# A change to a kernel

A Trainium2 kernel in raw Bass. Each change is traced through the code before it is run; then its result is given, and at the end why.

## The inputs

From the reference program:

~~~python
kernel_name = 'mk_seq_postln_d2_jaxref_r8_3ea232'
~~~

The reference program's inputs, by name, type and shape:

~~~text
L0_attn_x: float32 [4, 512, 256]
L0_attn_wq: float32 [256, 256]
L0_attn_wk: float32 [256, 64]
L0_attn_wv: float32 [256, 64]
L0_attn_wo: float32 [256, 256]
L0_attn_sink: float32 [1, 16, 1, 1]
L0_ffn_w_gate: int8 [256, 1024]
L0_ffn_w_up: int8 [256, 1024]
L0_ffn_w_down: int8 [1024, 256]
L0_ffn_s_gate: float32 [1024]
L0_ffn_s_up: float32 [1024]
L0_ffn_s_down: float32 [256]
L1_attn_w_qkv: float32 [768, 256]
L1_attn_b_qkv: float32 [768]
L1_attn_w_out: float32 [256, 256]
L1_attn_b_out: float32 [256]
L1_ffn_gate_w: float32 [16, 256]
L1_ffn_w1: bfloat16 [16, 176, 256]
L1_ffn_w2: bfloat16 [16, 256, 176]
L1_ffn_w3: bfloat16 [16, 176, 256]
L1_ffn_sw1: bfloat16 [352, 256]
L1_ffn_sw2: bfloat16 [256, 352]
L1_ffn_sw3: bfloat16 [352, 256]
~~~

## The kernel

This version passes the check below. Parts that the changes do not touch are left out, as marked.

~~~python
import numpy as np
import concourse.bass as bass
from concourse import mybir
from contextlib import ExitStack
F32, F32R, BF16 = mybir.dt.float32, mybir.dt.float32r, mybir.dt.bfloat16
I8, I32, U32 = mybir.dt.int8, mybir.dt.int32, mybir.dt.uint32
ALU = mybir.AluOpType
ACT = mybir.ActivationFunctionType
AX = mybir.AxisListType
P = 128
B, T, C = 4, 512, 256
NT, KC = T // P, C // P
H, HD = 16, 16
KVH0 = 4
HALF_WINDOW = 64
NG, GH = 4, 4
# ... lines 17 to 20 left out
E, I = 16, 176
# ... lines 22 to 24 left out
TOK = B * T
# ... lines 26 to 31 stand in the diff
STACK = 64
# ... lines 33 to 37 left out
    lo, hi = max(0, kt * P - HALF_WINDOW), min(T, (kt + 1) * P + HALF_WINDOW)
# ... lines 39 to 57 left out
MAX_HEADS = tuple([min(GH, 512 // query_tile_keys(l, t)[1]) for t in range(NT)] for l in (0, 1))
# ... lines 59 to 64 stand in the diff
    def at(self, turn, n):
        return self.sem, turn * self.per + (n + self.before + self.primed)
PEELED = 7
STEPS = 8
STEP_TURNS = (NS - PEELED) // STEPS
# ... lines 70 to 88 left out
def build(nc, x, wqkv0, wo0, sink, w_gate, w_up, w_down, s_gate, s_up, s_down,
# ... lines 90 to 92 left out
    def sb(name, shape, dt=F32):
        return scope[-1].enter_context(nc.sbuf_tensor(name, shape, dt))
    def signal(name, per, primed=0):
        return Signal(ctx.enter_context(nc.semaphore(name)), per, primed)
# ... lines 97 to 104 stand in the diff
        ident_r = sb("ident_r", [P, P], F32R)
# ... lines 106 to 113 left out
        neg_half = sb("neg_half", [P, 1])
# ... lines 115 to 127 stand in the diff
        ones_r = sb("ones_r", [P, P], F32R)
        xT = sb("xT", [P, 2, KC, T], F32R)
        y_tmp = sb("y_tmp", [P, 2, C])
        gw_raw = sb("gw_raw", [P, KC, E])
        gw_s = sb("gw_s", [P, 2, KC, E], F32R)
# ... lines 133 to 182 left out
        phase1.close()
# ... lines 184 to 211 stand in the diff
        act_a = sb("act_a", [P, 2, I])
        h_sb = sb("h_sb", [P, 2, I])
        hT = sb("hT", [IH, 2, 2, 2, P], F32R)
        ys_sb = sb("ys_sb", [P, 4, C])
        diag_w = sb("diag_w", [P, TT, 2, P])
        y_row = sb("y_row", [P, 8], U32)
        shift2 = sb("shift2", [P, TT])
        mv2 = sb("mv2", [P, TT, 2])
        stats2 = sb("stats2", [P, TT, 6])
        rstd2 = sb("rstd2", [P, TT])
# ... lines 222 to 244 left out
        SPLITS = ("o0", "x1", "x2", "o1")
        tr, hi, lo = (dict(zip(SPLITS, staged(n, *[NT] * len(SPLITS)))) for n in ("tr", "hi", "lo"))
# ... lines 247 to 262 left out
        var_done, rstd_done = (staged(n, NT, NT, NT) for n in ("var", "rstd"))
        rstd_put = staged("rstd_put", 2 * NT, 2 * NT, 2 * NT)
        normed = [signal(f"normed{i}", NT) for i in range(3)]
        gated, upped, silued, fused, f_hi, f_lo = (signal(s, NI) for s in ("gated", "upped", "silued", "fused", "f_hi", "f_lo"))
        down = signal("down", NT)
        logits, logit_kept = signal("logits", 1), signal("logit_kept", 1)
        DVE_STEPS = 7 * NT
        dve_step = signal("dve_step", DVE_STEPS)
        zero_x = signal("zero_x", 0)
# ... lines 272 to 280 stand in the diff
            "xg_tr", "xg_hi", "xg_lo", "sh_up", "sh_silu", "sh_h", "sh_htr", "sh_hhi", "sh_hlo", "sh_down", "sh_y"))
        xs_in = [signal(f"xs_in{r}", 0) for r in range(4)]
        ys_kept = [signal(f"ys_kept{r}", 0) for r in range(4)]
        xs_tr, xs_hi, xs_lo, e_up, e_silu, e_h, e_htr, e_hhi, e_hlo, e_down, e_y = (
            signal(n, 0) for n in ("xs_tr", "xs_hi", "xs_lo", "e_up", "e_silu", "e_h", "e_htr", "e_hhi", "e_hlo", "e_down", "e_y"))
        dst_put = signal("dst_put", 0)
        diag_put = signal("diag_put", 0)
# ... lines 288 to 291 left out
        tok_in = signal("tok_in", 0)
        back = w13_sb[:].rearrange("p e k n -> p (e k n)")[:, 0:TT * 2 * C].bitcast(F32).rearrange("p (t k c) -> p t k c", t=TT, k=2)
        block = ctx.enter_context(nc.Block())
        @block.sync
# ... lines 296 to 301 stand in the diff
            def batch(b, last):
                for l in (0, 1):
                    for g in range(NG):
                        sp.wait_ge(*sh_out[l].at(b, g + 1))
# ... lines 306 to 308 left out
                    if l == 0 and not last:
                        sp.wait_ge(*x0_in.at(b, 16))
                        sp.dma_start(x_all[:, (b + 1) * NT:(b + 2) * NT, 0:C], x_tiles[b + 1]).then_inc(x0_in.sem, 16)
# ... lines 312 to 319 stand in the diff
            batch(B - 1, True)
            def load(q, r):
# ... lines 322 to 329 stand in the diff
                for r in range(4):
                    load(m * 4 + (4 + r), r)
            for q in range(4 + (NS - 4) // 4 * 4, NS):
# ... lines 333 to 343 left out
        def _(pool):
            n_made = [0]
            def then(ins):
                n_made[0] += 1
# ... lines 348 to 354 stand in the diff
            then(pool.memset(ident[:], 0.0))
            then(pool.affine_select(out=ident[:], in_=ident[:], compare_op=ALU.not_equal, fill=1.0, base=0,
                                    pattern=[[-1, P]], channel_multiplier=1))
            then(pool.memset(ident_b[:], 0.0))
            then(pool.affine_select(out=ident_b[:], in_=ident_b[:], compare_op=ALU.not_equal, fill=1.0, base=0,
                                    pattern=[[-1, P]], channel_multiplier=1))
# ... lines 361 to 381 left out
            def rest_of_constants():
                then(pool.memset(causal_q[:], 0.0))
                then(pool.affine_select(out=causal_q[:], in_=causal_q[:], compare_op=ALU.is_ge, fill=MASKED, base=0,
                                        pattern=[[-1, P]], channel_multiplier=1))
                then(pool.memset(q_st[1][:].bitcast(F32), 0.0))
                then(pool.memset(v_aug[1][:], 0.0))
# ... lines 388 to 395 stand in the diff
                then(pool.affine_select(out=tri[:], in_=tri[:], compare_op=ALU.is_ge, fill=1.0, base=0,
                                        pattern=[[-1, P]], channel_multiplier=1))
                then(pool.iota(iota_s[:], pattern=[[P, NS]], base=0, channel_multiplier=0,
                               allow_small_or_imprecise_dtypes=True))
# ... lines 400 to 424 left out
            def project_rest(b, t):
# ... lines 426 to 430 left out
                pool.tensor_tensor(out=rot_c[:, 0:nh * HD].rearrange("p (h d) -> p h d", d=HD),
                                   in0=qkv_tile(0, t)[:, 0:nh * HD].rearrange("p (h d) -> p h d", d=HD),
                                   in1=cos, op=ALU.mult).then_inc(cosd.sem, 1)
# ... lines 434 to 436 left out
# ... lines 437 to 442 stand in the diff
                        pool.wait_ge(*var_done[i].at(b, t + 1))
                        pool.tensor_scalar(out=rstd[:, t:t + 1], in0=mv[:, t, 1:2], scalar1=EPS, scalar2=None,
                                           op0=ALU.add).then_inc(rstd_put[i].sem, 1)
# ... lines 446 to 449 left out
# ... lines 450 to 455 stand in the diff
# ... lines 456 to 489 left out
# ... lines 490 to 502 stand in the diff
                                        in_=ys_sb[:, r, :], in_offset=None).then_inc(ys_kept[r].sem, 16)
            for q in range(3):
                store(q, q)
            for m in range((NS - 3) // 4):
# ... lines 507 to 513 left out
        def _(act):
# ... lines 515 to 521 left out
            def load_table(i, func):
                act.activation(table_out[:, i:i + 1], table_in[:], func)
            act.wait_ge(start_dve.sem, 1)
            load_table(3, ACT.Exp)
            for row in (0, 32):
                act.dma_start(bias_raw[row:row + 1, 0:3 * C], b_qkv.unsqueeze(0)).then_inc(bias_in.sem, 16)
                act.dma_start(bias_raw[row:row + 1, 3 * C:4 * C], b_out.unsqueeze(0)).then_inc(bias_in.sem, 16)
            act.wait_ge(w_in[0].sem, 16)
            act.activation(wqkv_s[0][:, 0, :, :], w_raw[0][:], ACT.Copy).then_inc(w_hi.sem, 1)
            def split_hi(b, n, t, bank0=6):
                act.wait_ge(*tr[n].at(b, t + 1))
# ... lines 533 to 541 stand in the diff
                if 1 <= k <= NT:
                    act.wait_ge(*qkv[0].at(b, k))
                    act.activation(qkv_tile(0, k - 1), ps[:, 2, 0:NQKV[0]], ACT.Copy).then_inc(qkv_out.sem, 1)
# ... lines 545 to 572 left out
            def batch(b, last):
# ... lines 574 to 583 left out
                def attention(l):
# ... lines 585 to 607 left out
                    for s in range(NG + 2):
# ... lines 609 to 613 left out
                        if l == 0 and s < 2 and b >= 1:
# ... lines 615 to 621 stand in the diff
# ... lines 622 to 682 left out
# ... lines 683 to 701 stand in the diff
                    act.wait_ge(sh_up.sem, u + 1)
                    act.activation(act_a[:, u % 2, :], ps[:, u % 2, 0:I], ACT.Silu).then_inc(sh_silu.sem, 1)
                if u >= 1:
                    act.wait_ge(sh_htr.sem, u)
# ... lines 706 to 717 stand in the diff
                                   ACT.Copy).then_inc(xs_hi.sem, 1)
                if on(1):
                    act.wait_ge(e_up.sem, q)
                    act.activation(act_a[:, (r - 1) % 2, :], ps[:, (r - 1) % 2, 0:I], ACT.Silu).then_inc(e_silu.sem, 1)
# ... lines 722 to 737 left out
        def _(dve):
# ... lines 739 to 748 left out
            def split_lo(b, n, t, bank0=6):
                dve.wait_ge(*hi[n].at(b, t + 1))
                dve.tensor_tensor(out=xT[:, 1, :, t * P:(t + 1) * P],
                                  in0=ps[:, bank0 + t % 2, 0:C].rearrange("p (k q) -> p k q", k=KC),
                                  in1=xT[:, 0, :, t * P:(t + 1) * P].bitcast(F32),
                                  op=ALU.subtract).then_inc(lo[n].sem, 1)
# ... lines 755 to 802 left out
            def k_copy(b, l, t):
                n_blk = (KVH0, PAIRS)[l]
                dve.wait_ge(*k_tr[l].at(b, t + 1))
# ... lines 806 to 811 stand in the diff
                if k >= 2:
                    rope(b, 0, k - 2)
            def batch(b, last):
                steps = [0]
                def then(ins, carrier=False):
                    steps[0] += 1
                    ins.then_inc(dve_step.sem, 1)
                    dve.wait_ge(*dve_step.at(b, steps[0]))
                    if carrier:
                        dve.memset(carry[:, 0:1], 0.0)
# ... lines 822 to 891 left out
                for m in range(NI):
                    dve.wait_ge(*silued.at(b, m + 1))
                    dve.wait_ge(*upped.at(b, m + 1))
                    if m >= 2:
# ... lines 896 to 901 stand in the diff
# ... lines 902 to 906 left out
            dve.wait_ge(made.sem, MADE_EARLY)
# ... lines 908 to 911 left out
# ... lines 912 to 975 stand in the diff
                    dve.wait_ge(sh_silu.sem, u + 1)
                    dve.tensor_tensor(out=h_sb[:, u % 2, :], in0=ps[:, u % 2, I:2 * I], in1=act_a[:, u % 2, :],
                                      op=ALU.mult).then_inc(sh_h.sem, 1)
                if 1 <= u <= U:
# ... lines 980 to 983 left out
                if u >= 3 and u % 2 == 1:
                    t = (u - 3) // 2
                    dve.wait_ge(sh_down.sem, t + 1)
                    dve.tensor_tensor(out=y_all[:, t, :], in0=ps[:, 5 + t % 2, 0:C], in1=x_all[:, t, 0:C],
                                      op=ALU.add).then_inc(sh_y.sem, 1)
            def vector_step(q, r, on, before):
                if on(0):
                    dve.wait_ge(xs_hi.sem, q + 1)
                    dve.tensor_tensor(out=xsT[:, r % 2, 1, :, :], in0=ps[:, 3 + r % 2, 0:C].rearrange("p (k n) -> p k n", k=KC),
                                      in1=xsT[:, r % 2, 0, :, :].bitcast(F32), op=ALU.subtract).then_inc(xs_lo.sem, 1)
                    dve.scalar_tensor_tensor(out=y_row[:, q % 8:q % 8 + 1], in0=xs_sb[:, r, C + 1:C + 2], scalar=owner_f[:, q:q + 1],
                                             in1=xs_sb[:, r, C:C + 1], op0=ALU.not_equal, op1=ALU.add).then_inc(dst_put.sem, 1)
                if on(1):
                    dve.wait_ge(e_silu.sem, q)
                    dve.tensor_tensor(out=h_sb[:, (r - 1) % 2, :], in0=ps[:, (r - 1) % 2, I:2 * I], in1=act_a[:, (r - 1) % 2, :],
                                      op=ALU.mult).then_inc(e_h.sem, 1)
                if on(2):
                    dve.wait_ge(e_hhi.sem, q - 1)
                    dve.tensor_tensor(out=hT[:, (r - 2) % 2, 1, :, :], in0=ps[0:IH, 5 + (r - 2) % 2, 0:2 * P].rearrange("p (k n) -> p k n", k=2),
                                      in1=hT[:, (r - 2) % 2, 0, :, :].bitcast(F32), op=ALU.subtract).then_inc(e_hlo.sem, 1)
# ... lines 1004 to 1025 left out
        def _(pe):
# ... lines 1027 to 1048 left out
            def head_step(b, k):
                if k < NT:
                    split_tr(b, "x0", x_all[:, b * NT:(b + 1) * NT, :], x0_in.at(b, 16), k, bank0=0)
                if 1 <= k <= NT:
                    pe.wait_ge(*lo["x0"].at(b, k))
                    if k >= 2:
                        pe.wait_ge(*qkv_out.at(b, k - 1))
# ... lines 1056 to 1068 stand in the diff
                if t >= 1:
# ... lines 1070 to 1086 left out
            def batch(b, last):
# ... lines 1088 to 1261 left out
                for m in range(2, NI):
                    for w, bank0, sig, free in ((wg_sb, 0, gated, silued), (wu_sb, 2, upped, fused)):
                        pe.wait_ge(*free.at(b, m - 1))
                        for part in (0, 1):
                            for k in range(KC):
# ... lines 1267 to 1272 stand in the diff
                            pe.wait_ge(*f_lo.at(b, m + 1))
                        for part in (0, 1):
# ... lines 1275 to 1280 stand in the diff
            keep_clock(7, IDLE_LOAD)
# ... lines 1282 to 1286 left out
            pe.wait_ge(made.sem, MADE_EARLY)
            for t in range(NT):
                stack_tr(0, 0, t)
                keep_clock(7, IDLE_IN_STACK)
# ... lines 1291 to 1317 stand in the diff
                    for k in range(KC):
                        ins = pe.matmul(ps[:, u % 2, 0:2 * I], xgT[:, part, k, t % 4 * P:(t % 4 + 1) * P],
                                        w13_sb[:, E + u % 2, k, :], start=(part + k == 0), stop=(part == 1 and k == KC - 1))
# ... lines 1321 to 1328 left out
            def sh_downward(u):
# ... lines 1330 to 1336 left out
                                        start=(u % 2 + part + k == 0), stop=(u % 2 + part + k == 3))
# ... lines 1338 to 1343 stand in the diff
                    sh_upward(u)
                if 1 <= u <= U:
# ... lines 1346 to 1364 left out
            def tensor_step(q, r, on, before):
# ... lines 1366 to 1390 left out
                if on(3):
# ... lines 1392 to 1395 left out
                    for part in (0, 1):
                        for k in (0, 1):
                            ins = pe.matmul(ps[:, (2, 7)[(r - 3) % 2], 0:C], hT[:, (r - 3) % 2, part, k, :], w2_sb[:, bass.ds(e, 1), k, :],
# ... lines 1399 to 1405 stand in the diff
            run_steps(pe, tensor_step)
            pe.wait_ge(diag_put.sem, 2 * TT)
            pe.wait_ge(e_y.sem, NS)
            for t in range(TT):
                if t >= 8:
                    pe.wait_ge(y_norm.sem, t - 7)
                pe.matmul(ps[:, t % 8, 0:C], ident[:], y_all[:, t, :], start=True, stop=False)
                if t % NT == 0:
# ... lines 1414 to 1420 stand in the diff
    g = {n: np.asarray(v) for n, v in inputs.items()}
# ... lines 1422 to 1448 left out
~~~

## The check

Each version is built for the chip and then run in the instruction-level simulator with its race detector on. The run must end, and the outputs must be finite and agree with the reference within bounds. A version can fail by a data race, a semaphore race, a deadlock, NaN or inf, wrong values, a read of memory that it has not written, or a refusal by the build. The simulator fills memory that was never written with NaN and refuses most reads of bytes that still belong to an earlier tile. The race detector takes semaphore waits and drains, with what follows from them, as order. Queue order serves between TensorE's matmuls and transposes, except in the row-tile case below; on another engine it does not order a compute instruction's write after an earlier compute instruction's read, whatever the distance. It also counts as data races, when nothing orders them, two engines on one PSUM bank and 32-partition quadrant, reads included; two matmuls from different row tiles of one tiling mode into one bank and quadrant; and two Pool instructions in which different Q7 cores both read or both write the same 16 partitions, the cores being counted from each operand's start partition. A wait on an engine's compute instruction covers its earlier compute instructions. Most reads of SBUF or PSUM bytes last written under another tensor's name are refused, padding included.

## Change 1, to the kernel above

~~~diff
--- before.py
+++ after.py
@@ -26,6 +26,8 @@
 CX = C + 2
 TT = B * NT
 NS = (2 * TOK + E * (P - 1)) // P
+X3_AT, ROUTER_AT, CHOICE_AT, COUNT_AT, PLACE_AT = (1, 2), 3, 4, 5, 8
+ROUTER_JOB = 4 + NT
 EPS = 1e-5
 SCALE = HD ** -0.5
 MASKED = -1e30
@@ -59,6 +61,14 @@
 MAX_ITEMS = tuple([(t, j) for t in range(NT) for j in range(GH // MAX_HEADS[l][t])] for l in (0, 1))
 SUM_BANKS = ((0, 1, 2, 3), (4, 5, 2, 3), (0, 1, 5, 7))
 K_BANK = (4, 6)
+def in_job(t):
+    return t + (0 if t < 3 else NT if t == 3 else NT + 1)
+def x3_job(t):
+    return 3 + t
+def turned_jobs(job):
+    return job + 1 - (job > ROUTER_JOB)
+def job_bank(job):
+    return (2, 7)[job % 2]
 class Signal:
     def __init__(self, sem, per, primed=0, before=0):
         self.sem, self.per, self.primed, self.before = sem, per, primed, before
@@ -97,8 +107,8 @@
     def staged(name, *raises):
         sem = ctx.enter_context(nc.semaphore(name))
         return [Signal(sem, sum(raises), 0, sum(raises[:i])) for i in range(len(raises))]
-    xs_dram = nc.dram_tensor("slot_x", (NS * P, CX), F32, kind="Internal").ap()
-    ys_dram = nc.dram_tensor("token_y", (2 * TOK + 2 * NS * P, C), F32, kind="Internal").ap()
+    xs_dram = nc.dram_tensor("slot_x", (E * TOK, CX), F32, kind="Internal").ap()
+    ys_dram = nc.dram_tensor("token_y", (2 * TOK + 2 * E * P, C), F32, kind="Internal").ap()
     with ctx:
         ps = ctx.enter_context(nc.psum_tensor("ps", [P, 8, 512], F32))
         ident = sb("ident", [P, P])
@@ -115,13 +125,25 @@
         sink4 = sb("sink4", [P, H])
         iota_e = sb("iota_e", [P, E])
         zeros = sb("zeros", [P, C])
-        empty = sb("empty", [P, NS, 2])
+        empty = sb("empty", [P, E, 2])
         tri = sb("tri", [P, P], BF16)
         ones_b = sb("ones_b", [P, P], BF16)
-        scan_keep = sb("scan_keep", [P, E, TT])
+        region = sb("region", [P, E])
+        score = sb("score", [P, NT, E])
+        top8 = sb("top8", [P, NT, 8])
+        idx8 = sb("idx8", [P, NT, 8], U32)
+        idxf = sb("idxf", [P, NT, 2])
+        tsum = sb("tsum", [P, NT])
+        hot = sb("hot", [P, NT, 2, E])
+        chosen = sb("chosen", [P, NT, E], BF16)
+        chosen_sum = sb("chosen_sum", [P, B - 1, E], BF16)
+        sum_f = sb("sum_f", [P, E])
+        pos = sb("pos", [P, NT, E])
+        slot_f = sb("slot_f", [P, NT, 2])
+        slot = sb("slot", [P, TT, 2], U32)
+        topw_all = sb("topw_all", [P, TT, 2])
         ones_e = sb("ones_e", [P, E])
         iota_s = sb("iota_s", [P, NS])
-        logit_all = sb("logit_all", [P, TT, E])
         x_all = sb("x_all", [P, TT, CX])
         wo1_s = sb("wo1_s", [P, 2, KC, C], F32R)
         bout_r = sb("bout_r", [P, C], F32R)
@@ -184,28 +206,21 @@
         phase2 = ExitStack()
         scope.append(phase2)
         w13_sb = sb("w13_sb", [P, NE, KC, 2 * I], F32R)
-        score = sb("score", [P, TT, E])
-        top8 = sb("top8", [P, TT, 8])
-        idx8 = sb("idx8", [P, TT, 8], U32)
-        idxf = sb("idxf", [P, TT, 2])
-        tsum = sb("tsum", [P, TT])
-        topw_all = sb("topw_all", [P, TT, 2])
-        slot_f = sb("slot_f", [P, TT, 2])
-        slot = sb("slot", [P, TT, 2], U32)
         w2_sb = sb("w2_sb", [IH, NE, 2, C], F32R)
         y_all = sb("y_all", [P, TT, C])
-        hot_all = sb("hot_all", [P, TT, 2, E])
-        chosen = sb("chosen", [P, TT, E], BF16)
-        tile_tot = sb("tile_tot", [P, E, TT])
-        tile_inc = sb("tile_inc", [P, E, TT])
+        count = sb("count", [P, E])
+        beyond = sb("beyond", [P, E])
+        jump = sb("jump", [P, E])
         n_int = sb("n_int", [P, E], I32)
         room = sb("room", [P, E])
         room_inc = sb("room_inc", [P, E])
-        pos = sb("pos", [P, TT, E])
-        pos_hot = sb("pos_hot", [P, TT, 2, E])
         past = sb("past", [P, NS, E])
         owner_f = sb("owner_f", [P, NS])
         owner = sb("owner", [P, NS], I32)
+        past_rows = sb("past_rows", [P, NS, E])
+        row_f = sb("row_f", [P, NS])
+        last_f = sb("last_f", [P, NS])
+        row = sb("row", [P, NS], I32)
         xgT = sb("xgT", [P, 2, KC, T], F32R)
         xs_sb = sb("xs_sb", [P, 4, CX])
         xsT = sb("xsT", [P, 2, 2, KC, P], F32R)
@@ -272,9 +287,8 @@
         shared_in = signal("shared_in", 0)
         w13_in, w2_in, gw_in = signal("w13_in", 0), signal("w2_in", 0), signal("gw_in", 0)
         gw_split = signal("gw_split", 0)
-        exp_l = signal("exp_l", 0)
-        counted, place = signal("counted", 0), signal("place", 0)
-        slotted, owned = signal("slotted", 0), signal("owned", 0)
+        chosen_put, counted, slotted = signal("chosen_put", 1), signal("counted", 1), signal("slotted", 1)
+        place, owned = signal("place", 0), signal("owned", 0)
         scattered = signal("scattered", 0)
         U = SHARED * TT
         xg_tr, xg_hi, xg_lo, sh_up, sh_silu, sh_h, sh_htr, sh_hhi, sh_hlo, sh_down, sh_y = (signal(n, 0) for n in (
@@ -296,6 +310,7 @@
         def _(sp):
             raw = (wqkv0, wo0, wqkv1, wo1)
             x_tiles = x.rearrange("b (t p) c -> b p t c", p=P)
+            first_rows = xs_dram.rearrange("(e r) c -> r e c", r=TOK)[0:P]
             sp.dma_start(x_all[:, 0:NT, 0:C], x_tiles[0]).then_inc(x0_in.sem, 16)
             for i in range(1, 4):
                 sp.dma_start(w_raw[i][:], raw[i].rearrange("(k p) n -> p k n", p=P)).then_inc(w_in[i].sem, 16)
@@ -312,8 +327,8 @@
                     if l == 0 and b == 0:
                         sp.wait_ge(start_dve.sem, 1)
                         sp.wait_ge(empty_in.sem, 1)
-                        sp.dma_start(xs_dram.rearrange("(s p) c -> p s c", p=P)[:, :, C:CX], empty[:]).then_inc(zero_x.sem, 16)
-                        sp.dma_start(xs_dram.rearrange("(s p) c -> p s c", p=P)[:, :, 0:C], zeros[:].unsqueeze(1).to_broadcast([P, NS, C])
+                        sp.dma_start(first_rows[:, :, C:CX], empty[:]).then_inc(zero_x.sem, 16)
+                        sp.dma_start(first_rows[:, :, 0:C], zeros[:].unsqueeze(1).to_broadcast([P, E, C])
                                      ).then_inc(zero_x.sem, 16)
             for b in range(B - 1):
                 batch(b, False)
@@ -322,8 +337,10 @@
                 if not (isinstance(q, int) and q < 4):
                     sp.wait_ge(xs_tr.sem, q - 3)
                     sp.wait_ge(dst_put.sem, q - 3)
-                sp.dma_start(xs_sb[:, r, :], xs_dram.rearrange("(s p) c -> s p c", p=P)[q]).then_inc(xs_in[r].sem, 16)
+                first = sp.value_load(row[0:1, q:q + 1], min_val=0, max_val=E * TOK - P)
+                sp.dma_start(xs_sb[:, r, :], xs_dram[bass.ds(first, P), :]).then_inc(xs_in[r].sem, 16)
             sp.wait_ge(scattered.sem, 16 * 2 * TT)
+            sp.wait_ge(owned.sem, 2)
             for q in range(4):
                 load(q, q)
             for m in range((NS - 4) // 4):
@@ -348,7 +365,7 @@
                 ins.then_inc(made.sem, 1)
                 pool.wait_ge(made.sem, n_made[0])
             pool.wait_ge(start_dve.sem, 1)
-            pool.iota(empty[:, :, 0], pattern=[[2 * P, NS]], base=2 * TOK, channel_multiplier=2,
+            pool.iota(empty[:, :, 0], pattern=[[2 * P, E]], base=2 * TOK, channel_multiplier=2,
                       allow_small_or_imprecise_dtypes=True).then_inc(empty_in.sem, 1)
             pool.iota(x_all[:, :, C], pattern=[[2 * P, TT]], base=0, channel_multiplier=2,
                       allow_small_or_imprecise_dtypes=True).then_inc(tok_in.sem, 1)
@@ -388,8 +405,8 @@
                 then(pool.memset(v_aug[1][:, :, :, HD:HD + 1], 1.0))
                 then(pool.memset(kT[:, 2 * KVH0:H, :].bitcast(F32), 0.0))
                 then(pool.memset(ones_r[:].bitcast(F32), 1.0))
-                then(pool.memset(scan_keep[:], 1.0))
-                then(pool.memset(scan_keep[:, :, 0:1], 0.0))
+                then(pool.iota(region[:], pattern=[[TOK, E]], base=0, channel_multiplier=0,
+                               allow_small_or_imprecise_dtypes=True))
                 then(pool.memset(ones_e[:], 1.0))
                 then(pool.memset(ones_b[:], 1.0))
                 then(pool.memset(tri[:], 0.0))
@@ -437,6 +454,15 @@
             def head_step(b, k):
                 if 1 <= k <= NT:
                     project_rest(b, k - 1)
+            def scatter(turn):
+                if turn == 0:
+                    pool.wait_ge(zero_x.sem, 32)
+                    pool.wait_ge(tok_in.sem, 1)
+                pool.wait_ge(*slotted.at(turn, 1))
+                for t in range(turn * NT, (turn + 1) * NT):
+                    for k in (0, 1):
+                        pool.indirect_dma_start(out=xs_dram, out_offset=bass.IndirectOffsetOnAxis(ap=slot[:, t, k:k + 1], axis=0),
+                                                in_=x_all[:, t, :], in_offset=None).then_inc(scattered.sem, 16)
             def batch(b, last):
                 def rstd_of(i):
                     for t in range(NT):
@@ -450,6 +476,8 @@
                         pool.tensor_scalar(out=shift[:, t:t + 1], in0=mv[:, t, 0:1], scalar1=rstd[:, t:t + 1], scalar2=-1.0,
                                            op0=ALU.mult, op1=ALU.mult).then_inc(rstd_done[i].sem, 1)
                 for l in (0, 1):
+                    if l == 1 and b >= 1:
+                        scatter(b - 1)
                     if l == 1 and last:
                         pool.wait_ge(*roped[1].at(b, NT))
                         pool.wait_ge(*v_put[1].at(b, NT))
@@ -490,13 +518,7 @@
             for b in range(B - 1):
                 batch(b, False)
             batch(B - 1, True)
-            pool.wait_ge(zero_x.sem, 32)
-            pool.wait_ge(slotted.sem, 1)
-            pool.wait_ge(tok_in.sem, 1)
-            for t in range(TT):
-                for k in (0, 1):
-                    pool.indirect_dma_start(out=xs_dram, out_offset=bass.IndirectOffsetOnAxis(ap=slot[:, t, k:k + 1], axis=0),
-                                            in_=x_all[:, t, :], in_offset=None).then_inc(scattered.sem, 16)
+            scatter(B - 1)
             def store(q, r):
                 pool.wait_ge(e_y.sem, q + 1)
                 pool.indirect_dma_start(out=ys_dram, out_offset=bass.IndirectOffsetOnAxis(ap=y_row[:, q % 8:q % 8 + 1], axis=0),
@@ -533,9 +555,12 @@
                 act.activation(xT[:, 0, :, t * P:(t + 1) * P],
                                ps[:, bank0 + t % 2, 0:C].rearrange("p (k q) -> p k q", k=KC),
                                ACT.Copy).then_inc(hi[n].sem, 1)
-            def logits_out(turn):
+            def logits_out(turn, bank):
+                if turn >= 1:
+                    act.wait_ge(*slotted.at(turn - 1, 1))
                 act.wait_ge(*logits.at(turn, 1))
-                act.activation(logit_all[:, turn * NT:(turn + 1) * NT, :], ps[:, 0, 0:NT * E].rearrange("p (t e) -> p t e", e=E), ACT.Copy).then_inc(logit_kept.sem, 1)
+                act.activation(score[:], ps[:, bank, 0:NT * E].rearrange("p (t e) -> p t e", e=E), ACT.Exp,
+                               scale=-1.0).then_inc(logit_kept.sem, 1)
             def head_step(b, k):
                 if k < NT:
                     split_hi(b, "x0", k, bank0=0)
@@ -615,7 +640,7 @@
                             for t in (2 * s, 2 * s + 1):
                                 split_hi(b - 1, "x3", t, bank0=4)
                         if l == 0 and s == NG + 1 and b >= 1:
-                            logits_out(b - 1)
+                            logits_out(b - 1, 0)
                         g = s - 2
                         if g < 0:
                             continue
@@ -683,19 +708,22 @@
             for b in range(B - 1):
                 batch(b, False)
             batch(B - 1, True)
-            for t in range(NT):
-                split_hi(B - 1, "x3", t, bank0=4)
-            logits_out(B - 1)
-            act.wait_ge(*logit_kept.at(B - 1, 1))
-            act.activation(score[:], logit_all[:], ACT.Exp, scale=-1.0).then_inc(exp_l.sem, 1)
             load_table(2, ACT.Silu)
+            def turned_hi(job, dst):
+                act.wait_ge(xg_tr.sem, turned_jobs(job))
+                act.activation(dst, ps[:, job_bank(job), 0:C].rearrange("p (k q) -> p k q", k=KC), ACT.Copy).then_inc(xg_hi.sem, 1)
             def shared_in_hi(t):
-                act.wait_ge(xg_tr.sem, t + 1)
-                act.activation(xgT[:, 0, :, t % 4 * P:(t % 4 + 1) * P],
-                               ps[:, (2, 7)[t % 2], 0:C].rearrange("p (k q) -> p k q", k=KC), ACT.Copy).then_inc(xg_hi.sem, 1)
+                turned_hi(in_job(t), xgT[:, 0, :, t % 4 * P:(t % 4 + 1) * P])
             shared_in_hi(0)
             shared_in_hi(1)
             for u in range(U + 1):
+                if u in X3_AT:
+                    for t in (0, 1) if u == X3_AT[0] else (2, 3):
+                        turned_hi(x3_job(t), xT[:, 0, :, t * P:(t + 1) * P])
+                if u == ROUTER_AT:
+                    load_table(3, ACT.Exp)
+                    logits_out(B - 1, job_bank(ROUTER_JOB))
+                    load_table(2, ACT.Silu)
                 if u % 2 == 0 and u // 2 + 2 < TT:
                     shared_in_hi(u // 2 + 2)
                 if u < U:
@@ -706,12 +734,11 @@
                     act.activation(hT[:, (u - 1) % 2, 0, :, :],
                                    ps[0:IH, 3 + (u - 1) % 2, 0:2 * P].rearrange("p (k q) -> p k q", k=2),
                                    ACT.Copy).then_inc(sh_hhi.sem, 1)
-                if u < U:
-                    if u == 0:
-                        act.wait_ge(slotted.sem, 1)
-                    act.activation(diag_w[:, u // 2, u % 2, :], ident[:], ACT.Copy,
-                                   scale=topw_all[:, u // 2, u % 2:u % 2 + 1]).then_inc(diag_put.sem, 1)
+            act.wait_ge(*slotted.at(B - 1, 1))
             def scalar_step(q, r, on, before):
+                if on(0) and q < 2 * TT:
+                    act.activation(diag_w[:, q // 2, q % 2, :], ident[:], ACT.Copy,
+                                   scale=topw_all[:, q // 2, q % 2:q % 2 + 1]).then_inc(diag_put.sem, 1)
                 if on(0):
                     act.wait_ge(xs_tr.sem, q + 1)
                     act.activation(xsT[:, r % 2, 0, :, :], ps[:, 3 + r % 2, 0:C].rearrange("p (k n) -> p k n", k=KC),
@@ -806,6 +833,45 @@
                 dve.tensor_copy(kT[0:STACK, 0:2 * n_blk:2, t * P:(t + 1) * P],
                                 ps[0:STACK, K_BANK[l]:K_BANK[l] + 2, :].rearrange("p a (n q) -> p (a n) q", q=P)[:, 0:n_blk, :]
                                 ).then_inc(k_even[l].sem, 1)
+            n_place = [0]
+            def after(ins):
+                n_place[0] += 1
+                ins.then_inc(place.sem, 1)
+                dve.wait_ge(place.sem, n_place[0])
+            def score_of(turn):
+                dve.wait_ge(*logit_kept.at(turn, 1))
+                after(dve.tensor_scalar(out=score[:], in0=score[:], scalar1=1.0, scalar2=None, op0=ALU.add))
+                after(dve.reciprocal(score[:], score[:]))
+            def largest():
+                for t in range(NT):
+                    ins = dve.max(out=top8[:, t, :], in_=score[:, t, :])
+                after(ins)
+            def largest_at():
+                for t in range(NT):
+                    ins = dve.max_index(out=idx8[:, t, :], in_max=top8[:, t, :], in_values=score[:, t, :])
+                after(ins)
+            def one_hot(turn):
+                dve.tensor_tensor(out=tsum[:], in0=top8[:, :, 0], in1=top8[:, :, 1], op=ALU.add)
+                after(dve.tensor_copy(idxf[:], idx8[:, :, 0:2]))
+                dve.reciprocal(tsum[:], tsum[:])
+                after(dve.tensor_tensor(out=hot[:], in0=iota_e[:].unsqueeze(1).unsqueeze(1).to_broadcast([P, NT, 2, E]),
+                                        in1=idxf[:].unsqueeze(3).to_broadcast([P, NT, 2, E]), op=ALU.is_equal))
+            def choose(turn):
+                dve.tensor_tensor(out=chosen[:], in0=hot[:, :, 0, :], in1=hot[:, :, 1, :], op=ALU.add).then_inc(chosen_put.sem, 1)
+                dve.tensor_tensor(out=topw_all[:, turn * NT:(turn + 1) * NT, :], in0=top8[:, :, 0:2],
+                                  in1=tsum[:].unsqueeze(2).to_broadcast([P, NT, 2]), op=ALU.mult)
+                dve.tensor_copy(x_all[:, turn * NT:(turn + 1) * NT, C + 1], idxf[:, :, 0])
+                if turn < B - 1:
+                    dve.wait_ge(*chosen_put.at(turn, 1))
+                    after(dve.tensor_reduce(out=sum_f[:], in_=chosen[:].rearrange("p t e -> p e t"), axis=AX.X, op=ALU.add))
+                    dve.tensor_copy(chosen_sum[:, turn, :], sum_f[:])
+            def slots(turn, bank, c0):
+                dve.wait_ge(*counted.at(turn, 1))
+                after(dve.tensor_tensor(out=pos[:], in0=ps[:, bank, c0:c0 + NT * E].rearrange("p (t e) -> p t e", e=E),
+                                        in1=region[:].unsqueeze(1).to_broadcast([P, NT, E]), op=ALU.add))
+                after(dve.tensor_tensor(out=hot[:], in0=pos[:].unsqueeze(2).to_broadcast([P, NT, 2, E]), in1=hot[:], op=ALU.mult))
+                after(dve.tensor_reduce(out=slot_f[:], in_=hot[:], axis=AX.X, op=ALU.add))
+                dve.tensor_copy(slot[:, turn * NT:(turn + 1) * NT, :], slot_f[:]).then_inc(slotted.sem, 1)
             def head_step(b, k):
                 if k < NT:
                     split_lo(b, "x0", k, bank0=0)
@@ -896,6 +962,19 @@
                         dve.wait_ge(*f_lo.at(b, m - 1))
                     dve.scalar_tensor_tensor(out=fuse_sb[:, m % 2, :], in0=ps[:, 2 + m % 2, :], scalar=su_sb[:, m:m + 1],
                                              in1=gate_sb[:, m % 2, :], op0=ALU.mult, op1=ALU.mult).then_inc(fused.sem, 1)
+                    if b >= 1:
+                        if m == 0:
+                            score_of(b - 1)
+                        if m == 1:
+                            largest()
+                        if m == 2:
+                            largest_at()
+                        if m == 3:
+                            one_hot(b - 1)
+                        if m == 4:
+                            choose(b - 1)
+                if b >= 1:
+                    slots(b - 1, 7, 0)
                 norm(1, down, sd_sb[:])
                 if b == 0:
                     dve.wait_ge(made.sem, MADE)
@@ -912,64 +991,54 @@
             for b in range(B - 1):
                 batch(b, False)
             batch(B - 1, True)
-            for t in range(NT):
-                split_lo(B - 1, "x3", t, bank0=4)
-            n_place = [0]
-            def after(ins):
-                n_place[0] += 1
-                ins.then_inc(place.sem, 1)
-                dve.wait_ge(place.sem, n_place[0])
-            dve.wait_ge(exp_l.sem, 1)
-            after(dve.tensor_scalar(out=score[:], in0=score[:], scalar1=1.0, scalar2=None, op0=ALU.add))
-            after(dve.reciprocal(score[:], score[:]))
-            for t in range(TT):
-                ins = dve.max(out=top8[:, t, :], in_=score[:, t, :])
-            after(ins)
-            for t in range(TT):
-                ins = dve.max_index(out=idx8[:, t, :], in_max=top8[:, t, :], in_values=score[:, t, :])
-            after(ins)
-            dve.tensor_tensor(out=tsum[:], in0=top8[:, :, 0], in1=top8[:, :, 1], op=ALU.add)
-            after(dve.tensor_copy(idxf[:], idx8[:, :, 0:2]))
-            dve.reciprocal(tsum[:], tsum[:])
-            for s in (0, 1):
-                ins = dve.tensor_tensor(out=hot_all[:, :, s, :], in0=iota_e[:].unsqueeze(1).to_broadcast([P, TT, E]),
-                                        in1=idxf[:, :, s:s + 1].to_broadcast([P, TT, E]), op=ALU.is_equal)
-            after(ins)
-            dve.tensor_tensor(out=topw_all[:], in0=top8[:, :, 0:2], in1=tsum[:].unsqueeze(2).to_broadcast([P, TT, 2]), op=ALU.mult)
-            dve.tensor_tensor(out=chosen[:], in0=hot_all[:, :, 0, :], in1=hot_all[:, :, 1, :], op=ALU.add).then_inc(counted.sem, 1)
-            dve.wait_ge(counted.sem, 2)
-            after(dve.tensor_copy(tile_tot[:].rearrange("p e t -> p t e"), ps[:, 6, 0:TT * E].rearrange("p (t e) -> p t e", e=E)))
-            after(dve.tensor_tensor_scan(out=tile_inc[:].rearrange("p e t -> p (e t)"), data0=scan_keep[:].rearrange("p e t -> p (e t)"),
-                                         data1=tile_tot[:].rearrange("p e t -> p (e t)"), initial=0.0, op0=ALU.mult, op1=ALU.add))
-            after(dve.tensor_scalar(out=n_int[:], in0=tile_inc[:, :, TT - 1], scalar1=float(P - 1), scalar2=None, op0=ALU.add))
-            after(dve.tensor_scalar(out=n_int[:], in0=n_int[:], scalar1=7, scalar2=None, op0=ALU.logical_shift_right))
-            after(dve.tensor_scalar(out=room[:], in0=n_int[:], scalar1=float(P), scalar2=None, op0=ALU.mult))
-            after(dve.tensor_tensor_scan(out=room_inc[:], data0=ones_e[:], data1=room[:], initial=0.0, op0=ALU.mult, op1=ALU.add))
-            after(dve.tensor_tensor(out=room[:], in0=room_inc[:], in1=room[:], op=ALU.subtract))
-            after(dve.tensor_tensor(out=tile_inc[:], in0=tile_inc[:], in1=tile_tot[:], op=ALU.subtract))
-            after(dve.tensor_tensor(out=tile_inc[:], in0=tile_inc[:], in1=room[:].unsqueeze(2).to_broadcast([P, E, TT]), op=ALU.add))
-            after(dve.tensor_tensor(out=pos[:], in0=ps[:, 5, 0:TT * E].rearrange("p (t e) -> p t e", e=E),
-                                    in1=tile_inc[:].rearrange("p e t -> p t e"), op=ALU.add))
-            for s in (0, 1):
-                ins = dve.tensor_tensor(out=pos_hot[:, :, s, :], in0=pos[:], in1=hot_all[:, :, s, :], op=ALU.mult)
-                if s:
-                    after(ins)
-            after(dve.tensor_reduce(out=slot_f[:], in_=pos_hot[:], axis=AX.X, op=ALU.add))
-            dve.tensor_copy(x_all[:, :, C + 1], idxf[:, :, 0])
-            dve.tensor_copy(slot[:], slot_f[:]).then_inc(slotted.sem, 1)
-            after(dve.tensor_tensor(out=past[:], in0=iota_s[:].unsqueeze(2).to_broadcast([P, NS, E]),
-                                    in1=room_inc[:].unsqueeze(1).to_broadcast([P, NS, E]), op=ALU.is_ge))
-            after(dve.tensor_reduce(out=owner_f[:], in_=past[:], axis=AX.X, op=ALU.add))
-            dve.tensor_scalar(out=owner[:], in0=owner_f[:], scalar1=float(E - 1), scalar2=None, op0=ALU.min).then_inc(owned.sem, 1)
+            def turned_lo(job, dst, hi_part):
+                dve.wait_ge(xg_hi.sem, turned_jobs(job))
+                dve.tensor_tensor(out=dst, in0=ps[:, job_bank(job), 0:C].rearrange("p (k q) -> p k q", k=KC),
+                                  in1=hi_part.bitcast(F32), op=ALU.subtract).then_inc(xg_lo.sem, 1)
             def shared_in_lo(t):
-                dve.wait_ge(xg_hi.sem, t + 1)
-                dve.tensor_tensor(out=xgT[:, 1, :, t % 4 * P:(t % 4 + 1) * P],
-                                  in0=ps[:, (2, 7)[t % 2], 0:C].rearrange("p (k q) -> p k q", k=KC),
-                                  in1=xgT[:, 0, :, t % 4 * P:(t % 4 + 1) * P].bitcast(F32),
-                                  op=ALU.subtract).then_inc(xg_lo.sem, 1)
+                at = slice(t % 4 * P, (t % 4 + 1) * P)
+                turned_lo(in_job(t), xgT[:, 1, :, at], xgT[:, 0, :, at])
+            def place_tiles():
+                after(dve.tensor_scalar(out=n_int[:], in0=count[:], scalar1=float(P - 1), scalar2=None, op0=ALU.add))
+                after(dve.tensor_scalar(out=n_int[:], in0=n_int[:], scalar1=7, scalar2=None, op0=ALU.logical_shift_right))
+                dve.tensor_scalar(out=beyond[:], in0=count[:], scalar1=float(-P), scalar2=0.0, op0=ALU.add, op1=ALU.max)
+                after(dve.tensor_scalar(out=room[:], in0=n_int[:], scalar1=float(P), scalar2=None, op0=ALU.mult))
+                dve.memset(jump[:], 0.0)
+                after(dve.tensor_tensor_scan(out=room_inc[:], data0=ones_e[:], data1=room[:], initial=0.0, op0=ALU.mult, op1=ALU.add))
+                after(dve.tensor_tensor(out=jump[:, 0:E - 1], in0=beyond[:, 1:E], in1=beyond[:, 0:E - 1], op=ALU.subtract))
+                dve.tensor_scalar(out=room[:], in0=room[:], scalar1=-1.0, scalar2=float(TOK), op0=ALU.mult, op1=ALU.add)
+                dve.tensor_scalar(out=jump[:, 0:E - 1], in0=jump[:, 0:E - 1], scalar1=float(TOK), scalar2=None, op0=ALU.add)
+                after(dve.tensor_tensor(out=past[:], in0=iota_s[:].unsqueeze(2).to_broadcast([P, NS, E]),
+                                        in1=room_inc[:].unsqueeze(1).to_broadcast([P, NS, E]), op=ALU.is_ge))
+                dve.tensor_reduce(out=owner_f[:], in_=past[:], axis=AX.X, op=ALU.add)
+                after(dve.tensor_tensor(out=past_rows[:], in0=past[:], in1=room[:].unsqueeze(1).to_broadcast([P, NS, E]), op=ALU.mult))
+                dve.tensor_scalar(out=owner_f[:], in0=owner_f[:], scalar1=float(E - 1), scalar2=None, op0=ALU.min)
+                after(dve.tensor_reduce(out=row_f[:], in_=past_rows[:], axis=AX.X, op=ALU.add))
+                dve.tensor_copy(owner[:], owner_f[:]).then_inc(owned.sem, 1)
+                after(dve.tensor_tensor(out=past_rows[:], in0=past[:], in1=jump[:].unsqueeze(1).to_broadcast([P, NS, E]), op=ALU.mult))
+                dve.tensor_tensor(out=row_f[:], in0=row_f[:], in1=iota_s[:], op=ALU.add)
+                after(dve.tensor_reduce(out=last_f[:], in_=past_rows[:], axis=AX.X, op=ALU.add))
+                after(dve.scalar_tensor_tensor(out=row_f[:], in0=last_f[:], scalar=beyond[:, 0:1], in1=row_f[:], op0=ALU.add, op1=ALU.min))
+                dve.tensor_copy(row[:], row_f[:]).then_inc(owned.sem, 1)
             shared_in_lo(0)
             shared_in_lo(1)
             for u in range(U + 2):
+                if u in X3_AT:
+                    for t in (0, 1) if u == X3_AT[0] else (2, 3):
+                        at = slice(t * P, (t + 1) * P)
+                        turned_lo(x3_job(t), xT[:, 1, :, at], xT[:, 0, :, at])
+                if u == CHOICE_AT:
+                    score_of(B - 1)
+                    largest()
+                    largest_at()
+                    one_hot(B - 1)
+                    choose(B - 1)
+                    bank = job_bank(ROUTER_JOB)
+                    slots(B - 1, bank, NT * E)
+                    dve.tensor_copy(count[:], ps[:, bank, 2 * NT * E:2 * NT * E + E]).then_inc(xg_lo.sem, 1)
+                    dve.wait_ge(xg_lo.sem, ROUTER_JOB + 1)
+                if u == PLACE_AT:
+                    place_tiles()
                 if u % 2 == 0 and u // 2 + 2 < TT:
                     shared_in_lo(u // 2 + 2)
                 if u < U:
@@ -1056,13 +1125,33 @@
                     product(ps[:, 2, 0:NQKV[0]], k - 1, wqkv_s[0], 0, NQKV[0]).then_inc(qkv[0].sem, 1)
             def x3_tr(turn, t):
                 split_tr(turn, "x3", x_all[:, turn * NT:(turn + 1) * NT, :], None, t, bank0=4)
-            def router(turn):
+            def router(turn, bank=0):
                 for t in range(NT):
                     for i, (a, w_part) in enumerate(EXACT):
                         for k in range(KC):
-                            ins = pe.matmul(ps[:, 0, t * E:(t + 1) * E], xT[:, a, k, t * P:(t + 1) * P], gw_s[:, w_part, k, :],
+                            ins = pe.matmul(ps[:, bank, t * E:(t + 1) * E], xT[:, a, k, t * P:(t + 1) * P], gw_s[:, w_part, k, :],
                                             start=(i + k == 0), stop=(i == 2 and k == KC - 1))
                 ins.then_inc(logits.sem, 1)
+            def count_of(turn, bank, c0, totals):
+                pe.wait_ge(*chosen_put.at(turn, 1))
+                n = NT * E
+                dst = ps[:, bank, c0:c0 + n].rearrange("p (t e) -> p t e", e=E)
+                sums = [chosen_sum[:, past, :] for past in range(turn)]
+                ins = pe.matmul(dst, tri[:], chosen[:], start=True, stop=False, skip_group_check=True)
+                for t in range(NT - 1):
+                    more = NT - 1 - t
+                    ins = pe.matmul(dst[:, t + 1:NT, :], ones_b[:], chosen[:, t:t + 1, :].to_broadcast([P, more, E]),
+                                    start=False, stop=not sums and t == NT - 2, skip_group_check=True)
+                for past in range(turn):
+                    ins = pe.matmul(dst, ones_b[:], sums[past].unsqueeze(1).to_broadcast([P, NT, E]), start=False,
+                                    stop=past == turn - 1, skip_group_check=True)
+                if totals:
+                    dst = ps[:, bank, c0 + n:c0 + n + E]
+                    for t in range(NT):
+                        pe.matmul(dst, ones_b[:], chosen[:, t, :], start=(t == 0), stop=False, skip_group_check=True)
+                    for past in range(turn):
+                        ins = pe.matmul(dst, ones_b[:], sums[past], start=False, stop=past == turn - 1, skip_group_check=True)
+                ins.then_inc(counted.sem, 1)
             def stack_tr(b, l, t):
                 n_blk = (KVH0, PAIRS)[l]
                 pe.wait_ge(*st_lo[l].at(b, 2 * t + 1))
@@ -1267,6 +1356,8 @@
                                 ins = pe.matmul(ps[:, bank0 + m % 2, :], w[:, k, m * P:(m + 1) * P], xT[:, part, k, :],
                                                 start=(part + k == 0), stop=(part == 1 and k == KC - 1))
                         ins.then_inc(sig.sem, 1)
+                if b >= 1:
+                    count_of(b - 1, 7, 0, False)
                 for t in range(NT):
                     for m in range(NI):
                         if t == 0:
@@ -1275,6 +1366,8 @@
                             ins = pe.matmul(ps[:, SUM_BANKS[1][t], 0:C], fT[:, part, m, t * P:(t + 1) * P], wd_sb[:, m, :],
                                             start=(m + part == 0), stop=(m == NI - 1 and part == 1))
                     ins.then_inc(down.sem, 1)
+                    if t == 3 and b >= 1:
+                        pe.wait_ge(*slotted.at(b - 1, 1))
                     if t >= 2:
                         split_tr(b, "x2", x_all[:, b * NT:(b + 1) * NT, :], normed[1].at(b, t - 1), t - 2)
                 attention(1)
@@ -1291,27 +1384,21 @@
             for b in range(B - 1):
                 batch(b, False)
             batch(B - 1, True)
-            pe.wait_ge(*normed[2].at(B - 1, NT))
-            for t in range(NT):
-                x3_tr(B - 1, t)
-            pe.wait_ge(*lo["x3"].at(B - 1, NT))
-            router(B - 1)
+            def turn_in(job, t):
+                if job >= 2:
+                    pe.wait_ge(xg_lo.sem, job - 1)
+                for k in range(KC):
+                    ins = pe.transpose(ps[:, job_bank(job), k * P:(k + 1) * P], x_all[:, t, k * P:(k + 1) * P], ident[:])
+                ins.then_inc(xg_tr.sem, 1)
             def sh_input(t):
-                if t >= 2:
-                    pe.wait_ge(xg_lo.sem, t - 1)
-                for k in range(KC):
-                    ins = pe.transpose(ps[:, (2, 7)[t % 2], k * P:(k + 1) * P], x_all[:, t, k * P:(k + 1) * P], ident[:])
-                ins.then_inc(xg_tr.sem, 1)
+                turn_in(in_job(t), t)
             sh_input(0)
+            pe.wait_ge(*var_done[2].at(B - 1, NT))
             sh_input(1)
-            pe.wait_ge(counted.sem, 1)
-            all_chosen = chosen[:].rearrange("p t e -> p (t e)")
-            pe.matmul(ps[:, 5, 0:TT * E], tri[:], all_chosen, start=True, stop=True)
-            pe.matmul(ps[:, 6, 0:TT * E], ones_b[:], all_chosen, start=True, stop=True).then_inc(counted.sem, 1)
             pe.wait_ge(shared_in.sem, 32)
             def sh_upward(u):
                 t = u // 2
-                pe.wait_ge(xg_lo.sem, t + 1)
+                pe.wait_ge(xg_lo.sem, in_job(t) + 1)
                 if u >= 2:
                     pe.wait_ge(sh_h.sem, u - 1)
                 for part in (0, 1):
@@ -1338,6 +1425,15 @@
                 if u % 2:
                     ins.then_inc(sh_down.sem, 1)
             for u in range(U + 2):
+                if u in X3_AT:
+                    for t in (0, 1) if u == X3_AT[0] else (2, 3):
+                        pe.wait_ge(*normed[2].at(B - 1, t + 1))
+                        turn_in(x3_job(t), (B - 1) * NT + t)
+                if u == ROUTER_AT:
+                    pe.wait_ge(xg_lo.sem, x3_job(NT - 1) + 1)
+                    router(B - 1, job_bank(ROUTER_JOB))
+                if u == COUNT_AT:
+                    count_of(B - 1, job_bank(ROUTER_JOB), NT * E, True)
                 if u % 2 == 0 and u // 2 + 2 < TT:
                     sh_input(u // 2 + 2)
                 if u < U:
@@ -1399,7 +1495,7 @@
                                             start=(part + k == 0), stop=(part + k == 2))
                     ins.then_inc(e_down.sem, 1)
                 steps_done.append(q)
-            pe.wait_ge(owned.sem, 1)
+            pe.wait_ge(owned.sem, 2)
             pe.wait_ge(w13_in.sem, 16 * E // 4)
             pe.wait_ge(w2_in.sem, 16 * E // 4)
             pe.wait_ge(sh_y.sem, TT)
@@ -1414,7 +1510,7 @@
                     pe.wait_ge(back_in[t // NT].sem, 16)
                 pe.matmul(ps[:, t % 8, 0:C], diag_w[:, t, 0, :], back[:, t, 0, :], start=False, stop=False)
                 pe.matmul(ps[:, t % 8, 0:C], diag_w[:, t, 1, :], back[:, t, 1, :], start=False, stop=True).then_inc(y_sum.sem, 1)
-MADE_IDENT, MADE_EARLY, MADE = 4, 17, 32
+MADE_IDENT, MADE_EARLY, MADE = 4, 17, 31
 _INPUTS = ("x", "wqkv0", "wo0", "sink", "w_gate", "w_up", "w_down", "s_gate", "s_up", "s_down",
            "wqkv1", "b_qkv", "wo1", "b_out", "gate_w", "w13", "w2", "rotary")
 def lay_out(inputs):
~~~

### Trace

1. Hunks in order.
- Constants and job helpers: job 0 to 20, banks 2 and 7.
- DRAM: `xs_dram` is E*TOK rows, `ys_dram` 2*TOK+2*E*P rows.
- SBUF: router tensors move out of phase 2 and, `slot` and `topw_all` apart, shrink to NT; `scan_keep` and `logit_all` go; `count`, `beyond`, `jump`, `past_rows`, `row` are new.
- Semaphores: `chosen_put`, `counted`, `slotted` once per batch; `exp_l` goes; `owned` reaches 2.
- SP: zeroing of each region's first P rows, loads from a register row.
- Pool: `empty` iota, `region` iota, `scatter(turn)` inside batches.
- ACT: Exp straight into `score`, jobs, a late diagonal.
- DVE: choice spread over the FFN loop, `place_tiles`.
- PE: `count_of`, jobs, slotted wait at t == 3. `MADE` is 31.

2. Counts. Two `then` memsets of `scan_keep` leave and one `then` iota enters, so 32 becomes 31. The permanent space loses 248+1024+1024 = 2296 bytes and gains 1968. Phase 2 loses more than it gains, so space is not in question. `w2_sb` moves down inside phase 2. The phase 1 tensors below it are in left-out lines, so its aliasing cannot be settled here.

3. Is `region` or `tri` read before it is made? The first reader is turn 0, in batch 1. DVE has passed `dve.wait_ge(made.sem, MADE)` in batch 0 by then, and PE reaches `tri` after `chosen_put`, which comes from DVE. Both are covered.

4. Reuse of `score` between turns. ACT waits `slotted.at(turn - 1, 1)` before Exp, and DVE waits `logit_kept.at(turn, 1)`. The `slotted` increment is on the last DVE read of that turn (`slot_f`), so the new writes of `score`, `tsum`, `idxf`, `hot`, `sum_f` and `slot_f` all follow the old reads through the ACT round trip. Inside a turn, `tsum` is written before an `after(...)` whose wait covers it, then inverted in place, and the next `after` covers that. `chosen` is overwritten one turn later, after `counted` has been waited for. PE reads `chosen_sum` only for past < turn, written before the later `chosen_put`.

5. Bank 7 in batch b. Before the later gate matmuls (m from 2 on) PE needs the x1 low parts, the last readers of banks 6 and 7. `count_of(b-1, 7, 0, False)` then writes columns 0 to 63. Down sums use 4, 5, 2, 3. At t=2 the x2 transpose takes bank 6; at t=3 it takes bank 7 behind `slotted.at(b - 1, 1)`, which follows DVE's read of `pos`. DVE reaches `slots` before `norm(1, ...)`, and PE has issued the count before the down sums, so no cycle arises. `choose` needs m == 4; NI is in a left-out line.

6. Accumulation flags. The first matmul starts over all 64 columns. For t = 0, 1, 2 the product adds to tiles t+1..3, then past sums go to all four. With totals, `start=(t == 0)` clears the bank's bits but not its data, and the 64 position columns are already finished. Router columns 0:64 of bank 2 were read by ACT before `chosen_put`. Totals land at 128:144, where `2 * NT * E` reads them. Values are small integers, exact in BF16.

7. Job counts. PE order: 0, 1 | u=0: 2 | u=1: 3, 4 | u=2: 5, 6, 7 | u=3: router 8 | u=4: 9 | u=6: 10. Each transposed job waits `xg_lo >= job-1`, so the previous user of its bank is finished. Router waits 7, covering job 6 in bank 2. Job 9 waits 8, covering job 7 in bank 7. Job 10 waits 9, supplied by the `count` copy. `turned_jobs(9)` is 9: jobs 0 to 7 and 9. ACT and DVE walk the same order. Tile 3 waits `in_job(3)+1 = 8` at u=6, and tile 4 waits 10 at u=8.

8. Can DVE in u=4 stop PE before u=5? DVE waits there for `counted`. PE's u=4 work needs `sh_h >= 3`, and by the pattern of the printed lines `sh_h` 4 and `sh_hlo` 3, all given by DVE through u=3. PE then enters u=5 and runs `count_of` first. ACT's u=3 `logits_out` needs only the router from PE's u=3. It moves on.

9. Early start of the tail. Job 0 in bank 2 no longer waits for `normed[2]`. `SUM_BANKS[2]` is (0, 1, 5, 7), without 2. Job 1 in bank 7 and the up product in bank 0 follow `var_done[2]` NT, whose statistics come after the sums are read as far as printed lines show. x3 transposes wait `normed[2]` tile by tile. xT is overwritten only after `xg_tr`, later on PE than every earlier read of xT. ACT writes `xgT` (phase 2) earlier than before; what lies under it is in left-out lines.

10. `place_tiles`. For owner e, `row` is qP plus the sum of (TOK − room) over passed experts: e*TOK plus the offset inside the expert. The cap is e*TOK + beyond[e]. With all 16 passed, `jump[15]` is 0, giving 15*TOK + beyond[15], at most E*TOK − P. `owner_f` is clamped before `not_equal`, so repeated tiles pick the right half. Every in-place step has an `after` wait between its source and it: `room` after the scan, `past_rows` after the `row_f` reduction. A count under 128 reads zeroed rows; a larger count reads only scattered rows. No NaN row is read.

11. Scatter. Turn 0 waits `zero_x` 32 and `tok_in`; each turn waits `slotted`, given after `x_all[..., C + 1]`. Slots are unique, and a region holds TOK rows. SP waits for 16*2*TT and `owned` 2 before `value_load`.

12. Overlapping tiles. Spare tiles among the 47, and last tiles moved back, store the same `ys_dram` rows twice. Stores q and q+1 wait only for their own `e_y`, and the Trainium skill says DMAs on one queue are unordered. The values are the same products, so the result is right either way. Whether the detector resolves indirect rows across DMAs is not shown. It is the main doubt.

13. Diagonals. q = 0..31 gives 32 increments of `diag_put` for `2 * TT`, after the `slotted.at(B-1, 1)` wait. The repeated `load_table` writes have ACT-DVE-PE round trips between them.

14. Weighing: no certain fault is found in ordering, banks, counts or arithmetic. The riskiest new access is the count in bank 7, closed by the slotted wait at t == 3. The residual risks are duplicate `ys_dram` stores and hidden phase aliasing. The forecast is a pass with moderate confidence; a data race is the likeliest alternative.

Verdict before the run: it passes the check (chance of passing: 64 in 100).

### Result

The version failed with a data race.

~~~text
RaceCondition: Single-core race (core 0)
WRITE(token_y) without proper synchronization with prior op WRITE(token_y) that updates ys_kept0 to 16, but this WRITE only waited on ys_kept0 >= 0. Both are SDMA packets (numbered per (queue, engine) ring, over the whole run, in the order their producers registered them): prior is packet #45 on SWDGE queue 0 (qPoolDynamic) engine 11; current is packet #46 on SWDGE queue 0 (qPoolDynamic) engine 0: different SDMA engines of one queue, and nothing but a waited semaphore orders packets across engines. Remedy: wait the earlier DMA's semaphore before issuing the later one, or keep every packet of o [cut]
Prior Instruction I-1912 :  PL DMACopy out=[dt.float32@token_y_set:[[256, 8192], [1, 256]]] in=[dt.float32@ys_sb_set:[[1024, 128], [1, 256]], dt.uint32@y_row_set:[[8, 128], [1, 1]], R[Pool_last_index_1910]] queue=qPoolDynamic mode=Copy oob_is_err=True cce_op=AluOpType.bypass single_packet=False ant_dge_precooked=False  update:S[ys_kept0]+=16
Current Instruction I-1916 :  PL DMACopy out=[dt.float32@token_y_set:[[256, 8192], [1, 256]]] in=[dt.float32@ys_sb_set+256:[[1024, 128], [1, 256]], dt.uint32@y_row_set+1:[[8, 128], [1, 1]], R[Pool_last_index_1914]] queue=qPoolDynamic mode=Copy oob_is_err=True cce_op=AluOpType.bypass single_packet=False ant_dge_precooked=False  update:S[ys_kept1]+=16
~~~

## Trying a fix

Step 12 found it. I-1912 (packet #45, engine 11, `ys_kept0`) is store 0; I-1916 (packet #46, engine 0, `ys_kept1`) is store 1, which waited for `ys_kept0` >= 0. Each store must wait for its predecessor's semaphore; that covers moved-back and spare tiles alike. The remedy is cut.

~~~diff
--- before.py
+++ after.py
@@ -522,4 +522,6 @@
             def store(q, r):
                 pool.wait_ge(e_y.sem, q + 1)
+                if q >= 1:
+                    pool.wait_ge(ys_kept[(r - 1) % 4].sem, 16 * ((q + 3) // 4))
                 pool.indirect_dma_start(out=ys_dram, out_offset=bass.IndirectOffsetOnAxis(ap=y_row[:, q % 8:q % 8 + 1], axis=0),
                                         in_=ys_sb[:, r, :], in_offset=None).then_inc(ys_kept[r].sem, 16)
~~~

Store 1 now waits for `ys_kept[0]` >= 16, store 4 for `ys_kept[3]` >= 16, store 5 for `ys_kept[0]` >= 32, so every earlier store has landed before the next is issued. Each counted increment comes from an already issued store, so no cycle arises, and a later increment on that semaphore is ordered after the wait. The left-out calls likely pass integer `q` and `r` equal to `q % 4`. A fault in the final read-back could still be hidden. Chance of passing: 86 in 100.

The patched version passed the check.

The run confirms that chaining the stores ends the race; the patched version was not run on a chip. The chain also orders stores with disjoint rows, so it gives up every overlap between stores. Only stores that share a row need order, but the counts decide at run time which tiles do, so here a fixed wait stands between any two neighbouring stores. The forecast's "likely" on `q` and `r` guessed at left-out calls.

## Why change 1 failed

The message and the DMA skill page give the rule: only a waited semaphore orders DMAs across engines. Before the change each expert's rows were rounded up to whole tiles, so no two tiles shared a slot row. Now `op1=ALU.min` moves a last tile back over its predecessor.

On a chip both writers should carry equal bytes: same token, same expert weights, same row-wise arithmetic. Likely only the checker objects (not run).

The trace in hindsight. Step 12 saw the double write and the missing order. It then answered a different question, "the result is right either way", although the check also fails a version for a data race whatever the values. Its remaining doubt, whether indirect rows are resolved, was left open and then outweighed in step 14, which found "no certain fault". Step 14 also called the count in bank 7 "the riskiest new access", where step 12 had already made the double stores its main doubt; the run failed on the stores.

The printed code was enough. `store` waits `e_y` and signals `ys_kept[r]`, with a different r for q = 0 and q = 1, and the `min` in `place_tiles` makes rows overlap whenever a count above 128 is no multiple of 128. Spare tiles all start at the last expert's capped row, so they collide too when there are two of them or the last expert has tokens. The patched version keeps these rows and orders the stores.

The byte counts of step 2, 2296 against 1968, and the jobs 0 to 20 of step 1 hold on recount.

To carry over. When a change lets gathered tiles overlap and each tile is then scattered through row indices, check that no two unordered DMAs name one destination row. Equal data does not remove the race that the check reports.
